# A change to a kernel

A Trainium2 kernel in raw Bass. Each change is traced through the code before it is run; then its result is given, and at the end why.

## The inputs

From the reference program:

~~~python
kernel_name = 'mk_cond_seq_d4_seqx_r2_7553a3'
~~~

The reference program's inputs, by name, type and shape:

~~~text
x: float32 [8, 512, 512]
cond_256: float32 [8, 128]
L0_cond_norm_w: float32 [512, 128]
L0_cond_up_w: float32 [4096, 512]
L0_cond_down_w: float32 [512, 2048]
L1_cond_Wd: float32 [128, 512]
L1_cond_bd: float32 [128]
L1_cond_Wu: float32 [512, 128]
L1_cond_bu: float32 [512]
L1_cond_Wdd: float32 [65536, 128]
L1_cond_bdd: float32 [65536]
L1_cond_Wdu: float32 [65536, 128]
L1_cond_bdu: float32 [65536]
L2_cond_weight: float32 [512]
L2_cond_bias: float32 [512]
L2_cond_lin_w: float32 [512, 128]
L2_cond_lin_b: float32 [512]
L3_cond_attn_gamma_w: float32 [512, 128]
L3_cond_attn_beta_w: float32 [512, 128]
L3_cond_W_q: float32 [512, 512]
L3_cond_W_k: float32 [512, 512]
L3_cond_W_v: float32 [512, 512]
L3_cond_W_o: float32 [512, 512]
L3_cond_attn_alpha_w: float32 [512, 128]
L3_cond_ffn_gamma_w: float32 [512, 128]
L3_cond_ffn_beta_w: float32 [512, 128]
L3_cond_gate_w: float32 [2048, 512]
L3_cond_hidden_w: float32 [2048, 512]
L3_cond_out_w: float32 [512, 2048]
L3_cond_out_b: float32 [512]
L3_cond_ffn_alpha_w: float32 [512, 128]
~~~

## The kernel

This version passes the check below. Parts that the changes do not touch are left out, as marked.

~~~python
from contextlib import ExitStack
import concourse.bass as bass
from concourse import mybir
F32 = mybir.dt.float32
F16 = mybir.dt.float16
BF16 = mybir.dt.bfloat16
ALU = mybir.AluOpType
ACT = mybir.ActivationFunctionType
AX = mybir.AxisListType
P = 128
NB, S, D = 8, 512, 512
C = D // P
FF = 2048
NJ = FF // P
NH, DH = 16, 32
BN = 128
PIECE = 2048
UP_PIECES = 8
DOWN_PIECES = 4
RING = 4
# ... lines 21 to 28 stand in the diff
HY_PER_BATCH = HY_BLOCKS // NB
HY_CHUNKS = HY_PER_BATCH // HY_CHUNK
HY_USES = HY_CHUNKS // RING
HY_BANK = S // (2 * NB)
HY_HALF = HY_PER_BATCH // 2
assert HY_CHUNKS == NJ == UP_HALVES
# ... lines 35 to 39 left out
ROUND = 12582912.0
MAX_SCALE = 64.0
SCORE_SCALE = (NH / D) ** 0.5
G_SCALE = 16.0
assert G_SCALE == W_SCALE
FFN_RING = 2
# ... lines 46 to 49 left out
SQUARE_SLOTS = [7, 11]
SCALE_SLOTS = [10, 14]
HIGH_SLOT = 16
PREP_SLOTS = [0, 1, 2, 3, 4, 6, 9, 10, 13, 14]
# ... lines 54 to 59 stand in the diff
PV_LINB, PV_W, PV_B, PV_BU, PV_OUTB = range(5)
def layer0(nc, t, dram):
    with ExitStack() as ctx:
        def sb(name, shape, dt=F32):
            return ctx.enter_context(nc.sbuf_tensor(name, shape, dt))
        def sem(name):
            return ctx.enter_context(nc.semaphore(name))
        up_hi = sb("up_hi", [P, NJ, C, 2 * P], F16)
        up_lo = sb("up_lo", [P, NJ, C, 2 * P], F16)
        down_q = sb("down_q", [P, NJ, D], BF16)
        ring = sb("ring", [P, RING, HALF])
# ... lines 71 to 73 left out
        x_res = sb("x_res", [P, C, S])
# ... lines 75 to 86 left out
        hyw_hi = sb("hyw_hi", [P, 2, HALF], F16)
        hyw_lo = sb("hyw_lo", [P, 2, HALF], F16)
# ... lines 89 to 92 left out
        abs_sum = sb("abs_sum", [P, DOWN_HALVES])
        abs_tot = sb("abs_tot", [P, 1])
        w_mean = sb("w_mean", [P, 1])
        w_scale = sb("w_scale", [P, 1])
        w_mean127 = sb("w_mean127", [P, 1])
        ps_u = ctx.enter_context(nc.psum_tensor("ps_u", [P, 4, S], F32))
        ps_hy = ctx.enter_context(nc.psum_tensor("ps_hy", [P, 2, S], F32))
        ps_d = ctx.enter_context(nc.psum_tensor("ps_d", [P, S], F32))
# ... lines 101 to 105 left out
        ring_in = [sem(f"ring_in{s}") for s in range(RING)]
        piece_act = sem("piece_act")
        piece_dve = sem("piece_dve")
        consts_set = sem("consts_set")
        cond_split = sem("cond_split")
# ... lines 111 to 118 stand in the diff
        sumsq_ready = sem("sumsq_ready")
        sumsq_done = sem("sumsq_done")
        sqrt_done = sem("sqrt_done")
        rstd_ready = sem("rstd_ready")
# ... lines 123 to 138 left out
        y_ready = sem("y_ready")
        y_stored = sem("y_stored")
        hyw_hi_done = sem("hyw_hi_done")
        hyw_done = sem("hyw_done")
# ... lines 143 to 148 stand in the diff
            @block.sync
            def _(sp):
                sp.dma_start(condw, dram["cond_w"]).then_inc(condw_in, 16)
                sp.dma_start(cond[:], dram["cond"]).then_inc(condw_in, 16)
                sp.dma_start(x_next[:], dram["x"][0]).then_inc(x_next_in, 16)
# ... lines 154 to 170 stand in the diff
                    sp.dma_start(ring[:, k % RING, :],
                                 dram["hyper"][(HY_CHUNKS // 2) * p + k // 2, :, (k % 2) * HALF:(k % 2 + 1) * HALF])\
                        .then_inc(ring_in[k % RING], 16)
                def store_hyper(p, i):
                    sp.wait_ge(hy_copied, 4 * p + (2 * i + 2))
                    sp.dma_start(dram["hyper_out"][p, i], hy_out[:, i, :, :]).then_inc(hy_stored[i], 16)
                def store_y(p):
                    sp.wait_ge(y_ready, C * p + C)
                    sp.dma_start(dram["y"][p], x_res[:]).then_inc(y_stored, 16)
                def batch(b, last):
                    p = b - 1
                    if not (isinstance(b, int) and b == 1):
                        store_y(b - 2)
                        sp.wait_ge(y_stored, 16 * b + (-16))
                    sp.dma_start(x_res[:], dram["x"][p]).then_inc(x_res_in, 16)
                    if not last:
                        sp.wait_ge(h0_ready, C * b + C)
                        sp.dma_start(x_next[:], dram["x"][b + 1]).then_inc(x_next_in, 16)
                    for k in range(RING, HY_CHUNKS):
                        load_hyper(p, k)
                        if k == 13:
                            store_hyper(p, 0)
                    for k in range(RING):
# ... lines 194 to 200 stand in the diff
                batch(NB - 1, True)
                batch_tail = NB - 1
                store_y(NB - 2)
                sp.wait_ge(y_stored, 16 * (NB - 1))
                sp.dma_start(x_res[:], dram["x"][batch_tail]).then_inc(x_res_in, 16)
                for k in range(RING, HY_CHUNKS):
# ... lines 207 to 212 left out
                    sp.wait_ge(hy_stored[i], 16 * NB)
            @block.gpsimd
            def _(pool):
                nc.gpsimd.memset(t["ones"][:], 1.0).then_inc(consts_set, 1)
# ... lines 217 to 237 stand in the diff
                for i in range(8):
                    for c in range(C):
                        last = nc.tensor.matmul(ps_hy[:, 0, (C * i + c) * NB:(C * i + c + 1) * NB],
                                                condw[:, i, c * P:(c + 1) * P], cond[:], start=True, stop=True)
                last.then_inc(cond_done, 1)
                def sum_squares(n):
                    pe.wait_ge(sumsq_ready, n + 1)
                    nc.tensor.matmul(ps_sq[:], t["ones"][:], sumsq[:], start=True, stop=True)\
                        .then_inc(sumsq_done, 1)
                def hyper(p, k):
                    pe.wait_ge(hyw_done, HY_CHUNKS * p + (k + 1))
                    if k % 4 == 0 and not (isinstance(p, int) and p == 0 and k < 8):
                        pe.wait_ge(hy_copied, 4 * p + (k // 4 - 1))
                    for m in range(HY_CHUNK):
# ... lines 252 to 254 left out
                        nc.tensor.matmul(out, hyw_hi[:, k % 2, w], cond_hl[:], start=True, stop=False)
                        mm = nc.tensor.matmul(out, hyw_lo[:, k % 2, w], cond_h0[:], start=False, stop=True)
                    mm.then_inc(hy_mm, 1)
                def spread(p):
                    pe.wait_ge(max_col_ready, p + 1)
                    if not (isinstance(p, int) and p == 0):
                        pe.wait_ge(y_part, C * p)
                    for bank, col in ((ps_d, inv_col), (ps_sq, max_col)):
                        for k in range(4):
                            mm = nc.tensor.matmul(bank[:, k * P:(k + 1) * P],
                                                  col[:, k:k + 1].broadcast_to((P, P)), t["ident"][:],
                                                  start=True, stop=True)
# ... lines 267 to 272 stand in the diff
                    for j in range(NJ):
                        mm = nc.tensor.matmul(ps_d[:], down_q[:, j, c * P:(c + 1) * P], q[:, j, :],
                                              start=(j == 0), stop=(j == NJ - 1))
# ... lines 276 to 282 left out
                def batch(b, last):
                    first = isinstance(b, int) and b == 0
                    for j in range(NJ):
                        if first:
                            pe.wait_ge(piece_dve, j + 1)
                        if j >= 2:
                            pe.wait_ge(h_done, NJ * b + (j - 1))
                        elif not first:
# ... lines 291 to 302 left out
                        if not first:
                            if j == 0:
                                spread(b - 1)
                            else:
                                hyper(b - 1, j - 1)
                            if j in DOWN_SLOTS:
# ... lines 309 to 332 stand in the diff
                batch(NB - 1, True)
                spread(NB - 1)
                for k in range(HY_CHUNKS):
                    hyper(NB - 1, k)
                pe.wait_ge(h_done, NJ * NB)
                for j in range(NJ):
                    if j % 4 == 0:
                        pe.wait_ge(q_ready, 4 * (NB - 1) + j // 4 + 1)
                    for c in range(C):
                        mm = nc.tensor.matmul(ps_u[:, c, :], down_q[:, j, c * P:(c + 1) * P], q[:, j, :],
# ... lines 343 to 346 left out
            def _(act):
                def squares(n):
                    act.wait_ge(x_next_in, 16 * n + 16)
                    for c in range(C):
                        if c < 2:
                            if not (isinstance(n, int) and n == 0):
# ... lines 353 to 356 left out
                def high_parts(n):
                    if not (isinstance(n, int) and n == 0):
# ... lines 359 to 362 left out
                def root(n):
                    act.wait_ge(sumsq_done, n + 1)
                    if not (isinstance(n, int) and n == 0):
                        act.wait_ge(h0_ready, C * n)
                    nc.scalar.activation(rstd[:], ps_sq[:], ACT.Sqrt, bias=t["eps6"][:], scale=1.0 / D)\
                        .then_inc(sqrt_done, 1)
                def piece(n):
                    act.wait_ge(ring_in[n % RING], 16 * (n // RING + 1))
                    nc.scalar.activation(up_hi[:, n, :, :].rearrange("p c f -> p (c f)"),
                                         ring[:, n % RING, :], ACT.Copy, scale=UP_SCALE).then_inc(piece_act, 1)
                def hyper_high(p, k):
                    act.wait_ge(ring_in[k % RING], (16 * HY_USES) * p + 16 * (SETUP_USES + k // RING + 1))
                    if not (isinstance(p, int) and p == 0 and k < 2):
# ... lines 376 to 387 stand in the diff
                squares(0)
                act.wait_ge(cond_done, 1)
                nc.scalar.activation(t["cn"][:].rearrange("p i c b -> p (i c b)"), ps_hy[:, 0, 0:8 * C * NB],
# ... lines 391 to 393 left out
                for c in range(C):
                    nc.scalar.activation(t["tar"][:, c, :], t["cn"][:, CN_LIN, c, :], ACT.Tanh,
                                         bias=t["pvec"][:, PV_LINB, c:c + 1]).then_inc(cond_out, 1)
                root(0)
                piece(0)
                high_parts(0)
                for n in range(1, AHEAD):
                    piece(n)
                def batch(b, last):
                    first = isinstance(b, int) and b == 0
                    for j in range(NJ):
                        act.wait_ge(up_done, NJ * b + (j + 1))
                        if j >= 2:
                            act.wait_ge(h_done, NJ * b + (j - 1))
                        elif not first:
# ... lines 409 to 420 stand in the diff
                            hyper_high(b - 1, j)
                        if j == 11 and not last:
                            squares(b + 1)
                        if j == 13 and not last:
                            root(b + 1)
                    if not last:
                        high_parts(b + 1)
                batch(0, False)
                batch(1, False)
                with act.Fori(2, NB - 1) as b:
                    batch(b, False)
# ... lines 432 to 436 left out
            def _(dve):
                def add_squares(n):
                    dve.wait_ge(square_done, C * n + 2)
                    if not (isinstance(n, int) and n == 0):
                        dve.wait_ge(sumsq_done, n)
                    nc.vector.tensor_tensor(sumsq[:], tmp[:, 0, :], tmp[:, 1, :], ALU.add).then_inc(square_used, 2)
                    for c in range(2, C):
                        dve.wait_ge(square_done, C * n + (c + 1))
                        dve.wait_ge(square_used, C * n + c)
                        nc.vector.tensor_tensor(sumsq[:], sumsq[:], tmp[:, c % 2, :], ALU.add)\
                            .then_inc(square_used, 1)
                    dve.wait_ge(square_used, C * n + C)
                    dve.sem_inc(sumsq_ready, 1)
                def normalise(n):
                    dve.wait_ge(sqrt_done, n + 1)
                    nc.vector.reciprocal(rstd[:], rstd[:]).then_inc(rstd_ready, 1)
                    dve.wait_ge(rstd_ready, n + 1)
                    for c in range(C):
                        nc.vector.scalar_tensor_tensor(out=x_next[:, c, :], in0=x_next[:, c, :],
                                                       scalar=t["cn"][:, CN_NORM, c, bass.ds(n, 1)],
                                                       in1=rstd[:], op0=ALU.mult, op1=ALU.mult)\
# ... lines 458 to 463 left out
                def piece(n):
                    dve.wait_ge(piece_act, n + 1)
                    nc.vector.scalar_tensor_tensor(out=up_lo[:, n, :, :].rearrange("p c f -> p (c f)"),
# ... lines 467 to 477 stand in the diff
                                                   scalar=HW_SCALE, in1=hyw_hi[:, k % 2, :],
                                                   op0=ALU.mult, op1=ALU.subtract).then_inc(hyw_done, 1)
                def hyper_out(p, i):
                    dve.wait_ge(hy_mm, HY_CHUNKS * p + (4 * i + 4))
                    if not (isinstance(p, int) and p == 0):
                        dve.wait_ge(hy_stored[i // 2], 16 * p)
                    first = (i % 2) * HY_BANK
                    nc.vector.tensor_reduce(hy_out[:, i // 2, :, first:first + HY_BANK],
                                            ps_hy[:, i % 2, :].rearrange("p (m k b) -> p b m k", k=2, b=NB),
                                            AX.X, ALU.add).then_inc(hy_copied, 1)
                def track_max(b, g):
                    first, end = MAX_GROUPS[g], MAX_GROUPS[g + 1]
# ... lines 490 to 492 left out
                    nc.vector.tensor_reduce(max_row[:] if g else run_max[:],
                                            h[:, first:end, :].rearrange("p j s -> p s j"), AX.X, ALU.max,
                                            apply_absolute_value=True).then_inc(max_step, 1)
# ... lines 496 to 498 left out
                def max_columns(b):
                    dve.wait_ge(max_turned, b + 1)
                    nc.vector.tensor_reduce(max_col[:], ps_sq[:].rearrange("p (k s) -> p k s", k=4), AX.X, ALU.max)\
# ... lines 502 to 505 left out
                    nc.vector.reciprocal(inv_col[:], max_col[:]).then_inc(max_col_ready, 1)
                def quantise(p, g):
                    part = h[:, 4 * g:4 * g + 4, :]
                    if g == 0:
                        dve.wait_ge(max_spread, p + 1)
                        if not (isinstance(p, int) and p == 0):
                            dve.wait_ge(down_done, C * p)
                    nc.vector.scalar_tensor_tensor(out=part, in0=part, scalar=127.0,
                                                   in1=ps_d[:].unsqueeze(1).broadcast_to((P, 4, S)),
                                                   op0=ALU.mult, op1=ALU.mult).then_inc(scaled, 1)
                    dve.wait_ge(scaled, 4 * p + (g + 1))
                    nc.vector.tensor_scalar(q[:, 4 * g:4 * g + 4, :], part, ROUND, ROUND,
                                            ALU.add, ALU.subtract).then_inc(q_ready, 1)
                def y_chunk(p, c, src):
# ... lines 520 to 525 left out
                    nc.vector.scalar_tensor_tensor(out=y_tmp[:], in0=src, scalar=w_mean127[:],
                                                   in1=y_max[:], op0=ALU.mult, op1=ALU.mult).then_inc(y_part, 1)
                    dve.wait_ge(y_part, C * p + (c + 1))
                    nc.vector.tensor_tensor(x_res[:, c, :], y_tmp[:], x_res[:, c, :], ALU.add).then_inc(y_ready, 1)
                dve.wait_ge(cond_split, 1)
                nc.vector.scalar_tensor_tensor(out=cond_hl[:, NB:2 * NB], in0=cond[:], scalar=HC_SCALE,
                                               in1=cond_hl[:, 0:NB], op0=ALU.mult, op1=ALU.subtract)\
# ... lines 533 to 539 left out
                nc.vector.tensor_scalar(cn[:, CN_NORM], cn[:, CN_NORM], 1.0, ACT_SCALE, ALU.add, ALU.mult)\
                    .then_inc(derived, 1)
                nc.vector.tensor_tensor(t["w2"][:], pv[:, PV_W, :], pv[:, PV_W, :], ALU.mult).then_inc(derived, 1)
                nc.vector.tensor_tensor(t["tar"][:], t["tar"][:], row(PV_B), ALU.add).then_inc(derived, 1)
                dve.wait_ge(derived, 3)
                nc.vector.tensor_tensor(t["tar"][:], t["tar"][:], row(PV_W), ALU.mult).then_inc(derived, 1)
                dve.wait_ge(derived, 4)
                nc.vector.tensor_tensor(t["tar"][:], t["tar"][:], row(PV_B), ALU.add).then_inc(derived, 1)
                nc.vector.tensor_scalar(cn[:, CN_AA], cn[:, CN_AA], 1.0 / W_SCALE, None, ALU.mult).then_inc(derived, 1)
                nc.vector.tensor_tensor(t["outb"][:], cn[:, CN_FA], row(PV_OUTB), ALU.mult).then_inc(derived, 1)
                dve.wait_ge(derived, 7)
                nc.vector.tensor_copy(t["ident16"][:], t["ident"][:]).then_inc(derived, 1)
                nc.vector.scalar_tensor_tensor(out=t["base"][:], in0=base_b, scalar=0.1, in1=t["base"][:],
                                               op0=ALU.mult, op1=ALU.add).then_inc(derived, 1)
                dve.wait_ge(derived, 9)
                piece(0)
                normalise(0)
                low_parts(0)
                for n in range(1, AHEAD):
                    piece(n)
                def batch(b, last):
                    first = isinstance(b, int) and b == 0
                    for j in range(NJ):
                        if not first and j in QUANT_SLOTS:
                            quantise(b - 1, QUANT_SLOTS.index(j))
                        dve.wait_ge(gelu_done, NJ * b + (j + 1))
                        if not first and j % 4 == 0:
                            dve.wait_ge(q_ready, 4 * b + (j // 4 - 3))
# ... lines 568 to 573 stand in the diff
                        else:
                            hyper_low(b - 1, j)
                            if j in (5, 9, 13):
                                hyper_out(b - 1, (j - 5) // 4)
                            if j - 1 in DOWN_SLOTS:
                                y_chunk(b - 1, DOWN_SLOTS.index(j - 1), ps_d[:])
                        if j in MAX_GROUPS[1:-1]:
                            track_max(b, MAX_GROUPS.index(j) - 1)
                        if j == 11 and not last:
# ... lines 583 to 607 stand in the diff
                batch(0, False)
                batch(1, False)
                with dve.Fori(2, NB - 1) as b:
                    batch(b, False)
# ... lines 612 to 621 left out
def layers123(nc, t, dram):
    with ExitStack() as ctx:
        def sb(name, shape, dt=F32):
            return ctx.enter_context(nc.sbuf_tensor(name, shape, dt))
        def sem(name):
            return ctx.enter_context(nc.semaphore(name))
        w_hi = sb("w_hi", [P, 4, C, D], F16)
        w_lo = sb("w_lo", [P, 4, C, D], F16)
# ... lines 630 to 638 left out
        wb = sb("wb", [P, 2, D])
# ... lines 640 to 655 left out
        ps_s = ctx.enter_context(nc.psum_tensor("ps_s", [P, 4, S], F32))
# ... lines 657 to 716 left out
        with nc.Block() as block:
            @block.sync
            def _(sp):
                sp.dma_start(xa[:], dram["y"][0]).then_inc(x1_in, 16)
                sp.dma_start(raw[:], dram["hyper_out"][:, :, :, 0, :].rearrange("a i p m -> p (a i) m"))\
                    .then_inc(raw_in, 16)
                def store_residual(n):
                    sp.wait_ge(a_part, C * n + C)
                    sp.dma_start(dram["x3"][n], xa[:]).then_inc(x3_stored, 16)
# ... lines 726 to 733 left out
                for i in range(4):
                    if i >= 2:
                        sp.wait_ge(w_lo_done, i - 1)
                    sp.dma_start(prob[:, i % 2, :, :], dram["w_attn"][i]).then_inc(w_in[i % 2], 16)
# ... lines 738 to 740 left out
                def batch(b, last):
                    if not (isinstance(b, int) and b == 0):
                        sp.wait_ge(x4_stored, 16 * b)
                    sp.dma_start(xr[:], dram["x3"][b]).then_inc(xr_in, 16)
# ... lines 745 to 756 left out
                    sp.dma_start(dram["x4"][b], xr[:]).then_inc(x4_stored, 16)
# ... lines 758 to 763 left out
            def _(pool):
                nc.gpsimd.memset(mean[:], 1.0 / D).then_inc(presets, 1)
# ... lines 766 to 769 left out
                def add_chunks(n, k):
                    if k == 0:
                        src = xa
                        pool.wait_ge(x2_done, C * n + C)
                    else:
                        src = sq
                        pool.wait_ge(sq_done, 2 * n + k)
                    nc.gpsimd.tensor_tensor(pair[:], src[:, 0:2, :], src[:, 2:4, :], ALU.add).then_inc(pair_done, 1)
                    pool.wait_ge(pair_done, 3 * n + k + 1)
                    nc.gpsimd.tensor_tensor(total[:], pair[:, 0, :], pair[:, 1, :], ALU.add).then_inc(total_ready, 1)
                def normalise(b, g):
# ... lines 781 to 784 left out
                    nc.gpsimd.tensor_tensor(n[:, 0, :], n[:, 0, :], n[:, 1, :], ALU.add).then_inc(nrm_step, 1)
                    pool.wait_ge(nrm_inv, C * b + g + 1)
                    pool.wait_ge(nrm_step, 12 * b + 3 * g + 1)
                    nc.gpsimd.tensor_tensor(n[:, 0, :], n[:, 0, :], n[:, 2, :], ALU.mult).then_inc(nrm_step, 1)
# ... lines 789 to 938 left out
            def _(act):
                def relu(n):
                    act.wait_ge(prep_mm, PREP_STEPS * n + 1)
                    nc.scalar.activation(dn[:], ps_m[:], ACT.Relu, bias=t["bd"][:]).then_inc(dn_done, 1)
                    act.wait_ge(dn_done, n + 1)
                    act.sem_inc(m_free, 1)
# ... lines 945 to 950 left out
                def root(n, k):
# ... lines 952 to 955 left out
                    act.sem_inc(m_free, 1)
# ... lines 957 to 959 left out
                def project(n):
# ... lines 961 to 963 left out
                    for m in range(12):
                        act.wait_ge(qkv_mm, 12 * n + m + 1)
                        if m < 8:
                            dst, src = halves[:, 2 * (m // 4), m % 4, :], ps_s[:, m % 4, :]
                        else:
                            dst = vs[:, m % 4, :, 0:DH]
                            src = ps_s[:, m % 4, :].rearrange("p (h d) -> p h d", d=DH)
                        nc.scalar.activation(dst, src, ACT.Copy, scale=1.0 / W_SCALE).then_inc(qkv_hi, 1)
# ... lines 972 to 986 left out
                def batch(b, last):
                    if not last:
                        act.wait_ge(x3_stored, 16 * b + 16)
                        act.dma_start(xa[:], dram["y"][b + 1]).then_inc(x1_in, 16)
# ... lines 991 to 993 left out
                    for i in range(NH + 3):
# ... lines 995 to 1020 left out
                        if i < NH:
# ... lines 1022 to 1025 left out
                            act.sem_inc(m_free, 1)
# ... lines 1027 to 1043 left out
            def _(dve):
                def adapter_weights(n):
# ... lines 1046 to 1048 left out
                    nc.vector.scalar_tensor_tensor(out=wb[:].rearrange("p a d -> p (a d)"),
# ... lines 1050 to 1052 left out
                                                   op0=ALU.mult, op1=ALU.add).then_inc(wb_done, 1)
                def adapter_out(n, c):
                    dve.wait_ge(prep_mm, PREP_STEPS * n + c + 2)
                    nc.vector.scalar_tensor_tensor(out=xa[:, c, :], in0=ps_m[:], scalar=t["pvec"][:, PV_BU, c:c + 1],
                                                   in1=xa[:, c, :], op0=ALU.add, op1=ALU.add).then_inc(x2_done, 1)
                    dve.wait_ge(x2_done, C * n + c + 1)
                    dve.sem_inc(m_free, 1)
                def centre(n):
# ... lines 1061 to 1065 left out
                    dve.sem_inc(m_free, 1)
                def inverse(n, k):
# ... lines 1068 to 1070 left out
                    nc.vector.reciprocal(invert_col[:], root_col[:]).then_inc(inv_done, 1)
                def scale_by_inverse(n, k):
# ... lines 1073 to 1077 left out
                    dve.sem_inc(m_free, 1)
                def condition(n, k):
                    dst = xa if k == 0 else sq
                    for c in range(C):
                        if k == 0:
                            scale, bias = t["w2"][:, c:c + 1], t["tar"][:, c, bass.ds(n, 1)]
                        else:
                            scale, bias = t["cn"][:, CN_AG, c, bass.ds(n, 1)], t["cn"][:, CN_AB, c, bass.ds(n, 1)]
                        nc.vector.tensor_scalar(dst[:, c, :], dst[:, c, :], scale, bias, ALU.mult, ALU.add)\
                            .then_inc(x3_part if k == 0 else a_part, 1)
                    if k == 0:
                        dve.wait_ge(x3_part, C * n + C)
                        dve.sem_inc(x3_done, 1)
# ... lines 1091 to 1093 left out
                def project(n):
                    for m in range(12):
                        dve.wait_ge(qkv_hi, 12 * n + m + 1)
                        src = ps_s[:, m % 4, :]
                        if m < 8:
                            dst, hi = halves[:, 2 * (m // 4) + 1, m % 4, :], halves[:, 2 * (m // 4), m % 4, :]
                        else:
                            dst, hi = vs[:, m % 4, :, DH:2 * DH], vs[:, m % 4, :, 0:DH]
                            src = src.rearrange("p (h d) -> p h d", d=DH)
                        nc.vector.scalar_tensor_tensor(out=dst, in0=src, scalar=1.0 / W_SCALE, in1=hi,
                                                       op0=ALU.mult, op1=ALU.subtract).then_inc(qkv_lo, 1)
# ... lines 1105 to 1108 left out
                def o_low(b, g):
# ... lines 1110 to 1113 left out
                    dve.sem_inc(o_done, 1)
# ... lines 1115 to 1129 left out
                def batch(b, last):
                    for i in range(NH + 2):
                        if i < NH:
                            for f in range(2):
# ... lines 1134 to 1136 left out
                                nc.vector.tensor_reduce(q_max[:, 2 * f:2 * f + 2], ps_s[:, 2 * f:2 * f + 2, :],
                                                        AX.X, ALU.max).then_inc(max_half, 1)
# ... lines 1139 to 1144 left out
                            nc.vector.scalar_tensor_tensor(out=neg_max[:, :, 1], in0=q_max[:],
                                                           scalar=-1.0 / MAX_SCALE, in1=neg_max[:, :, 0],
                                                           op0=ALU.mult, op1=ALU.subtract).then_inc(neg_ready, 1)
# ... lines 1148 to 1191 left out
def layer3_ffn(nc, t, dram):
    with ExitStack() as ctx:
        def sb(name, shape, dt=F32):
            return ctx.enter_context(nc.sbuf_tensor(name, shape, dt))
        def sem(name):
            return ctx.enter_context(nc.semaphore(name))
# ... lines 1198 to 1201 left out
        ring = sb("ring_c", [P, FFN_RING, PIECE])
        x_next = sb("x_next_c", [P, C, S])
        x_res = sb("x_res_c", [P, C, S])
# ... lines 1205 to 1216 left out
        ring_in = [sem(f"ring_in_c{s}") for s in range(FFN_RING)]
# ... lines 1218 to 1240 left out
        with nc.Block() as block:
            @block.sync
            def _(sp):
                sp.dma_start(x_next[:], dram["x4"][0]).then_inc(x_next_in, 16)
                for n in range(FFN_PIECES):
                    if n >= FFN_RING:
                        sp.wait_ge(piece_lo, n - FFN_RING + 1)
                    src = dram["gate_hidden"][n] if n < UP_PIECES else dram["out_w"][n - UP_PIECES]
                    sp.dma_start(ring[:, n % FFN_RING, :], src).then_inc(ring_in[n % FFN_RING], 16)
                def batch(b, last):
                    if not (isinstance(b, int) and b == 0):
                        sp.wait_ge(y_stored, 16 * b)
                    sp.dma_start(x_res[:], dram["x4"][b]).then_inc(x_res_in, 16)
                    if not last:
                        sp.wait_ge(f_ready, C * b + C)
                        sp.dma_start(x_next[:], dram["x4"][b + 1]).then_inc(x_next_in, 16)
                    sp.wait_ge(y_ready, C * b + C)
                    sp.dma_start(dram["out"][b], x_res[:]).then_inc(y_stored, 16)
# ... lines 1259 to 1267 left out
                    nc.tensor.matmul(ps_sq[:], t["ones"][:], sumsq[:], start=True, stop=True)\
# ... lines 1269 to 1309 left out
            def _(act):
# ... lines 1311 to 1326 left out
                def piece(n):
                    act.wait_ge(ring_in[n % FFN_RING], 16 * (n // FFN_RING + 1))
# ... lines 1329 to 1362 left out
            def _(dve):
                def add_squares(n):
                    dve.wait_ge(square_done, C * n + 2)
                    nc.vector.tensor_tensor(sumsq[:], tmp[:, 0, :], tmp[:, 1, :], ALU.add).then_inc(square_used, 2)
# ... lines 1367 to 1372 left out
                    dve.sem_inc(sumsq_ready, 1)
                def normalise(n):
                    dve.wait_ge(sqrt_done, n + 1)
                    nc.vector.reciprocal(rstd[:], rstd[:]).then_inc(rstd_ready, 1)
                    dve.wait_ge(rstd_ready, n + 1)
                    for c in range(C + 1):
                        if c < C:
# ... lines 1380 to 1382 left out
                            nc.vector.tensor_tensor(part, x_next[:, c, :], rstd[:], ALU.mult).then_inc(n_done, 1)
# ... lines 1384 to 1391 left out
                def piece(n):
# ... lines 1393 to 1397 left out
                    nc.vector.scalar_tensor_tensor(out=part(gh_lo, out_lo), in0=ring[:, n % FFN_RING, :],
                                                   scalar=W_SCALE, in1=part(gh_hi, out_hi),
                                                   op0=ALU.mult, op1=ALU.subtract).then_inc(piece_lo, 1)
# ... lines 1401 to 1405 left out
                def batch(b, last):
                    for j in range(NJ + 1):
                        if j < NJ:
# ... lines 1409 to 1411 left out
                            nc.vector.scalar_tensor_tensor(out=g[:, j % 2, :], in0=ps_u[:, 2 * (j % 2), :],
                                                           scalar=1.0 / (W_SCALE * G_SCALE), in1=silu[:, j % 2, :],
                                                           op0=ALU.mult, op1=ALU.mult).then_inc(g_done, 1)
# ... lines 1415 to 1421 left out
                    for c in range(C):
                        nc.vector.tensor_scalar(x_res[:, c, :], x_res[:, c, :], t["outb"][:, c, bass.ds(b, 1)], None,
                                                ALU.add).then_inc(bias_added, 1)
# ... lines 1425 to 1436 left out
INPUTS = ["x", "cond", "ident", "cond_w", "pvec", "bd", "base_w", "base_b", "up", "down", "hyper",
          "w_attn", "gate_hidden", "out_w"]
def program(nc, ins, out):
    dram = dict(zip(INPUTS, ins))
    dram["out"] = out
    dram["y"] = nc.dram_tensor("y", [NB, P, C, S], F32, kind="Internal").ap()
    dram["x3"] = nc.dram_tensor("x3", [NB, P, C, S], F32, kind="Internal").ap()
    dram["x4"] = nc.dram_tensor("x4", [NB, P, C, S], F32, kind="Internal").ap()
    dram["hyper_out"] = nc.dram_tensor("hyper_out", [NB, 2, P, NB, HY_HALF], F32, kind="Internal").ap()
# ... lines 1446 to 1454 left out
def kernel(**a):
# ... lines 1456 to 1493 left out
    for name in INPUTS:
# ... lines 1495 to 1497 left out
        ins.append(nc.dram_tensor(f"in_{name}", v.shape, mybir.dt.from_np(v.dtype), kind="ExternalInput").ap())
# ... lines 1499 to 1503 left out
~~~

## The check

Each version is built for the chip and then run in the instruction-level simulator with its race detector on. The run must end, and the outputs must be finite and agree with the reference within bounds. A version can fail by a data race, a semaphore race, a deadlock, NaN or inf, wrong values, a read of memory that it has not written, or a refusal by the build. The simulator fills memory that was never written with NaN and refuses most reads of bytes that still belong to an earlier tile.

## Change 1, to the kernel above

~~~diff
--- before.py
+++ after.py
@@ -21,8 +21,10 @@
 HALF = PIECE // 2
 UP_HALVES = 2 * UP_PIECES
 DOWN_HALVES = 2 * DOWN_PIECES
-SETUP_HALVES = UP_HALVES + 2 * DOWN_HALVES
+SIDE = 4
+SETUP_HALVES = UP_HALVES + DOWN_HALVES - SIDE
 SETUP_USES = SETUP_HALVES // RING
+TERNARY_ORDER = [0, 1, 4, 5, 6, 7, 2, 3]
 AHEAD = 3
 HY_BLOCKS = 2 * BN * C
 HY_CHUNK = HALF // P
@@ -54,6 +56,7 @@
 NORM_SLOTS = [8, 12, 16]
 MAX_GROUPS = [0, 4, 8, 12, 15, 16]
 MAX_STEPS = 2 * (len(MAX_GROUPS) - 1) - 1
+TERNARY_SLOTS = {15: [0, 1], 16: [2, 3], 17: [4, 5], 18: [6, 7]}
 QUANT_SLOTS = [0, 2, 4, 6]
 DOWN_SLOTS = [8, 10, 12]
 CN_NORM, CN_LIN, CN_AG, CN_AB, CN_AA, CN_FG, CN_FB, CN_FA = range(8)
@@ -111,8 +114,12 @@
         cond_done = sem("cond_done")
         cond_out = sem("cond_out")
         derived = sem("derived")
+        abs_done = sem("abs_done")
         wsum = sem("wsum")
         wstep = sem("wstep")
+        side_in = sem("side_in")
+        ternary_pool = sem("ternary_pool")
+        ternary_dve = sem("ternary_dve")
         down_ready = sem("down_ready")
         square_done = sem("square_done")
         square_used = sem("square_used")
@@ -143,6 +150,12 @@
         hy_mm = sem("hy_mm")
         hy_copied = sem("hy_copied")
         hy_stored = [sem(f"hy_stored{i}") for i in range(2)]
+        minus_round = sb("minus_round", [P, 1])
+        side = [hyw_hi[:].rearrange("p k m -> p (k m)").bitcast(F32),
+                hyw_lo[:].rearrange("p k m -> p (k m)").bitcast(F32)] + \
+               [x_res[:, 2 * i:2 * i + 2, :].rearrange("p c s -> p (c s)") for i in range(2)]
+        def down_half(n):
+            return side[n] if n < SIDE else ring[:, (UP_HALVES + n - SIDE) % RING, :]
         condw = h[:, 0:8, :]
         base_b = h[:, 8:10, :]
         with nc.Block() as block:
@@ -154,17 +167,20 @@
                 for dst, src in ((t["ident"][:], "ident"), (t["pvec"][:], "pvec"), (t["bd"][:], "bd"),
                                  (t["base"][:], "base_w"), (base_b, "base_b")):
                     sp.dma_start(dst, dram[src]).then_inc(const_in, 16)
+                def half_piece(name, n):
+                    return dram[name][n // 2, :, (n % 2) * HALF:(n % 2 + 1) * HALF]
                 for n in range(SETUP_HALVES):
                     if n >= RING:
                         sp.wait_ge(piece_act, n - RING + 1)
                         sp.wait_ge(piece_dve, n - RING + 1)
-                    m = n if n < UP_HALVES else (n - UP_HALVES) % DOWN_HALVES
-                    src = dram["up" if n < UP_HALVES else "down"][m // 2, :, (m % 2) * HALF:(m % 2 + 1) * HALF]
-                    sp.dma_start(ring[:, n % RING, :], src).then_inc(ring_in[n % RING], 16)
-                    if n == UP_HALVES:
+                    sp.dma_start(ring[:, n % RING, :],
+                                 half_piece("up", n) if n < UP_HALVES else half_piece("down", n - UP_HALVES + SIDE))\
+                        .then_inc(ring_in[n % RING], 16)
+                    if n in range(6, 6 + SIDE):
+                        sp.dma_start(side[n - 6], half_piece("down", n - 6)).then_inc(side_in, 16)
+                    if n == UP_HALVES - 1:
                         sp.wait_ge(h0_ready, C)
                         sp.dma_start(x_next[:], dram["x"][1]).then_inc(x_next_in, 16)
-                sp.wait_ge(piece_dve, SETUP_HALVES)
                 def load_hyper(p, k):
                     if not (isinstance(p, int) and p == 0 and k < RING):
                         sp.wait_ge(hyw_done, HY_CHUNKS * p + (k - RING + 1))
@@ -194,7 +210,9 @@
                         load_hyper(b, k)
                     store_hyper(p, 1)
                 for k in range(RING):
+                    sp.wait_ge(down_ready, TERNARY_ORDER.index(SIDE + k) + 1)
                     load_hyper(0, k)
+                sp.wait_ge(down_ready, DOWN_HALVES)
                 batch(1, False)
                 with sp.Fori(2, NB - 1) as b:
                     batch(b, False)
@@ -217,21 +235,11 @@
                 nc.gpsimd.memset(t["eps6"][:], 1e-6).then_inc(consts_set, 1)
                 nc.gpsimd.memset(t["eps5"][:], 1e-5).then_inc(consts_set, 1)
                 nc.gpsimd.memset(cond_h0[:, NB:2 * NB], 0.0).then_inc(consts_set, 1)
+                nc.gpsimd.memset(minus_round[:], -ROUND).then_inc(consts_set, 1)
                 pool.wait_ge(wstep, 4)
-                for n in range(DOWN_HALVES):
-                    m = UP_HALVES + DOWN_HALVES + n
-                    piece = ring[:, m % RING, :]
-                    pool.wait_ge(ring_in[m % RING], 16 * (m // RING + 1))
-                    nc.gpsimd.tensor_scalar(piece, piece, w_scale[:], ROUND, ALU.mult, ALU.add)\
-                        .then_inc(down_ready, 1)
-                    pool.wait_ge(down_ready, 3 * n + 1)
-                    nc.gpsimd.tensor_scalar(piece, piece, -ROUND, 1.0, ALU.add, ALU.mult)\
-                        .then_inc(down_ready, 1)
-                    pool.wait_ge(down_ready, 3 * n + 2)
-                    nc.gpsimd.tensor_scalar(down_q[:, 2 * n:2 * n + 2, :].rearrange("p j d -> p (j d)"), piece,
-                                            1.0, -1.0, ALU.min, ALU.max).then_inc(down_ready, 1)
-                    pool.wait_ge(down_ready, 3 * n + 3)
-                    nc.gpsimd.memset(abs_tot[:], 0.0).then_inc(piece_dve, 1)
+                for n in TERNARY_ORDER:
+                    nc.gpsimd.tensor_scalar(down_half(n), down_half(n), w_scale[:], 1.0, ALU.mult, ALU.min)\
+                        .then_inc(ternary_pool, 1)
             @block.tensor
             def _(pe):
                 pe.wait_ge(condw_in, 32)
@@ -267,6 +275,8 @@
                     mm.then_inc(max_spread, 1)
                 def down(p, c):
                     if c == 0:
+                        if isinstance(p, int) and p == 0:
+                            pe.wait_ge(down_ready, DOWN_HALVES)
                         pe.wait_ge(q_ready, 4 * p + 4)
                     else:
                         pe.wait_ge(y_part, C * p + c)
@@ -309,24 +319,23 @@
                                 down(b - 1, DOWN_SLOTS.index(j))
                         if j == 13 and not last:
                             sum_squares(b + 1)
-                    if first:
-                        pe.wait_ge(wstep, 1)
-                        nc.tensor.matmul(ps_d[:, 0:1], t["ones"][:], abs_tot[:], start=True, stop=True)\
-                            .then_inc(wsum, 1)
-                    else:
+                        if first and j == 14:
+                            pe.wait_ge(wstep, 1)
+                            nc.tensor.matmul(ps_d[:, 0:1], t["ones"][:], abs_tot[:], start=True, stop=True)\
+                                .then_inc(wsum, 1)
+                    if not first:
                         hyper(b - 1, NJ - 1)
                         down(b - 1, C - 1)
                     if not last:
                         pe.wait_ge(sqrt_done, b + 2)
                     turn(b)
-                pe.wait_ge(consts_set, 4)
+                pe.wait_ge(consts_set, 5)
                 sum_squares(0)
                 pe.wait_ge(cond_out, 1)
                 pe.wait_ge(const_in, 80)
                 pe.wait_ge(cond_split, 3)
                 batch(0, False)
                 pe.wait_ge(wstep, 2)
-                pe.wait_ge(down_ready, 3 * DOWN_HALVES)
                 batch(1, False)
                 with pe.Fori(2, NB - 1) as b:
                     batch(b, False)
@@ -376,12 +385,17 @@
                         act.wait_ge(hy_mm, HY_CHUNKS * p + (k - 1))
                     nc.scalar.activation(hyw_hi[:, k % 2, :], ring[:, k % RING, :], ACT.Copy, scale=HW_SCALE)\
                         .then_inc(hyw_hi_done, 1)
+                def ternary(i):
+                    n = TERNARY_ORDER[i]
+                    act.wait_ge(ternary_dve, i + 1)
+                    nc.scalar.activation(down_q[:, 2 * n:2 * n + 2, :].rearrange("p j d -> p (j d)"), down_half(n),
+                                         ACT.Identity, bias=minus_round[:]).then_inc(down_ready, 1)
                 def keep_max(p):
                     act.wait_ge(max_spread, p + 1)
                     if not (isinstance(p, int) and p == 0):
                         act.wait_ge(y_part, C * p)
                     nc.scalar.activation(y_max[:], ps_sq[:], ACT.Copy).then_inc(y_max_ready, 1)
-                act.wait_ge(consts_set, 4)
+                act.wait_ge(consts_set, 5)
                 act.wait_ge(condw_in, 32)
                 nc.scalar.activation(cond_hl[:, 0:NB], cond[:], ACT.Copy, scale=HC_SCALE).then_inc(cond_split, 1)
                 nc.scalar.activation(cond_h0[:, 0:NB], cond[:], ACT.Copy, scale=HC_SCALE).then_inc(cond_split, 1)
@@ -409,12 +423,12 @@
                             act.wait_ge(h_done, NJ * b)
                         nc.scalar.activation(gelu[:, j % 2, :], ps_u[:, 2 * (j % 2) + 1, :], ACT.Gelu,
                                              scale=1.0 / (UP_SCALE * ACT_SCALE)).then_inc(gelu_done, 1)
+                        if first or isinstance(b, int) and b == 1:
+                            for i in TERNARY_SLOTS.get(b * NJ + j, []):
+                                ternary(i)
                         if first:
                             if j + AHEAD < UP_HALVES:
                                 piece(j + AHEAD)
-                            if j + AHEAD == UP_HALVES:
-                                act.wait_ge(piece_act, UP_HALVES)
-                                act.sem_inc(piece_act, 2 * DOWN_HALVES)
                         else:
                             if j == 0:
                                 keep_max(b - 1)
@@ -467,11 +481,26 @@
                                                    in0=ring[:, n % RING, :], scalar=UP_SCALE,
                                                    in1=up_hi[:, n, :, :].rearrange("p c f -> p (c f)"),
                                                    op0=ALU.mult, op1=ALU.subtract).then_inc(piece_dve, 1)
-                def abs_piece(n):
-                    m = UP_HALVES + n
-                    dve.wait_ge(ring_in[m % RING], 16 * (m // RING + 1))
-                    nc.vector.tensor_reduce(abs_sum[:, n:n + 1], ring[:, m % RING, :], AX.X, ALU.add,
-                                            apply_absolute_value=True).then_inc(piece_dve, 1)
+                def abs_half(n):
+                    m = UP_HALVES + n - SIDE
+                    if n < SIDE:
+                        dve.wait_ge(side_in, 16 * SIDE)
+                    else:
+                        dve.wait_ge(ring_in[m % RING], 16 * (m // RING + 1))
+                    nc.vector.tensor_reduce(abs_sum[:, n:n + 1], down_half(n), AX.X, ALU.add,
+                                            apply_absolute_value=True).then_inc(abs_done, 1)
+                def down_scale():
+                    dve.wait_ge(wsum, 1)
+                    nc.vector.tensor_scalar(w_mean[:], ps_d[:, 0:1], 1.0 / (FF * D), 1e-5, ALU.mult, ALU.max)\
+                        .then_inc(wstep, 1)
+                    dve.wait_ge(wstep, 2)
+                    nc.vector.tensor_scalar(w_mean127[:], w_mean[:], 1.0 / 127.0, None, ALU.mult).then_inc(wstep, 1)
+                    nc.vector.reciprocal(w_scale[:], w_mean[:]).then_inc(wstep, 1)
+                    dve.wait_ge(wstep, 4)
+                def ternary(i):
+                    half = down_half(TERNARY_ORDER[i])
+                    dve.wait_ge(ternary_pool, i + 1)
+                    nc.vector.tensor_scalar(half, half, -1.0, ROUND, ALU.max, ALU.add).then_inc(ternary_dve, 1)
                 def hyper_low(p, k):
                     dve.wait_ge(hyw_hi_done, HY_CHUNKS * p + (k + 1))
                     nc.vector.scalar_tensor_tensor(out=hyw_lo[:, k % 2, :], in0=ring[:, k % RING, :],
@@ -568,6 +597,9 @@
                         nc.vector.scalar_tensor_tensor(out=h[:, j, :], in0=ps_u[:, 2 * (j % 2), :],
                                                        scalar=1.0 / (UP_SCALE * ACT_SCALE), in1=gelu[:, j % 2, :],
                                                        op0=ALU.mult, op1=ALU.mult).then_inc(h_done, 1)
+                        if first or isinstance(b, int) and b == 1:
+                            for i in TERNARY_SLOTS.get(b * NJ + j, []):
+                                ternary(i)
                         if first:
                             if j + AHEAD < UP_HALVES:
                                 piece(j + AHEAD)
@@ -583,25 +615,20 @@
                             add_squares(b + 1)
                         if j == 13 and not last:
                             normalise(b + 1)
-                        if first and j >= NJ - 2:
-                            for n in range(4):
-                                abs_piece(4 * (j - NJ + 2) + n)
+                        if first:
+                            if 9 <= j < 9 + SIDE:
+                                abs_half(j - 9)
+                            if j == 13:
+                                for n in range(SIDE, DOWN_HALVES):
+                                    abs_half(n)
+                                dve.wait_ge(abs_done, DOWN_HALVES)
+                                nc.vector.tensor_reduce(abs_tot[:], abs_sum[:], AX.X, ALU.add).then_inc(wstep, 1)
+                            if j == 14:
+                                down_scale()
                     track_max(b, len(MAX_GROUPS) - 2)
-                    if first:
-                        dve.wait_ge(piece_dve, UP_HALVES + DOWN_HALVES)
-                        nc.vector.tensor_reduce(abs_tot[:], abs_sum[:], AX.X, ALU.add).then_inc(wstep, 1)
                     if not last:
                         low_parts(b + 1)
-                    if first:
-                        dve.wait_ge(wsum, 1)
-                        nc.vector.tensor_scalar(w_mean[:], ps_d[:, 0:1], 1.0 / (FF * D), 1e-5, ALU.mult, ALU.max)\
-                            .then_inc(wstep, 1)
-                        dve.wait_ge(wstep, 2)
-                        nc.vector.tensor_scalar(w_mean127[:], w_mean[:], 1.0 / 127.0, None, ALU.mult)\
-                            .then_inc(wstep, 1)
-                        nc.vector.reciprocal(w_scale[:], w_mean[:]).then_inc(wstep, 1)
-                        dve.wait_ge(wstep, 4)
-                    else:
+                    if not first:
                         hyper_out(b - 1, 3)
                         y_chunk(b - 1, C - 1, ps_d[:])
                     max_columns(b)
~~~

### Trace

1. The hunks in order.
 - Constants: SIDE=4, SETUP_HALVES=16+8-4=20, SETUP_USES=5, TERNARY_ORDER.
 - TERNARY_SLOTS, keyed by b*NJ+j.
 - New semaphores abs_done, side_in, ternary_pool, ternary_dve.
 - `minus_round`; `side` views over hyw_hi, hyw_lo, x_res; `down_half`.
 - SP: one pass over the down halves, four into `side`, a moved x_next load, `piece_dve` wait removed.
 - SP: hyper loads and batch(1) gated on down_ready.
 - Pool: fifth constant, scaling and min only.
 - PE: down_ready wait in `down`, ones-matmul moved to j==14, consts_set 5, old down_ready wait removed.
 - ACT: `ternary`, bulk piece_act increment removed.
 - DVE: abs_half, down_scale, ternary, all inside batches 0 and 1.

2. Shapes and indices. HALF=1024. hyw_hi is [P,2,1024] F16, 2048 halves, so the bitcast gives 1024 fp32. Each x_res view is 2*512=1024 fp32. SP loads ring n=16..19 with `half_piece("down", n - UP_HALVES + SIDE)`, halves 4..7, into slots 0..3. `down_half(4)` is ring slot (16+4-4)%4=0, and `down_half(7)` is slot 3. Side loads at n=6..9 take halves 0..3. All eight halves are loaded once, each to the place `down_half` names.

3. Ring counts. Slot 0 receives n=0,4,8,12,16: five DMAs, 80. `abs_half(4)` has m=16 and waits 16*(4+1)=80, which matches. The first hyper load is the sixth, 96, and `hyper_high(0,0)` waits 16*(5+0+1)=96. For p=1 the extra is 16*HY_USES=64, four uses, which also matches. side_in gets four DMAs and the only wait is 16*4=64, the full count, so no partial sum can satisfy it.

4. Could SP block in setup? n=15 needs piece_act and piece_dve at 12: pieces 0..11, issued by j=8. It then waits `h0_ready, C`, fed by normalise(0)/low_parts(0) before batch 0. x[1] is needed by `squares(1)` at j=11 on ACT, and SP is there after j=8. n=19 needs 16, reached with piece(15) at j=12. No later SP wait asks piece_act or piece_dve for more than 16, so dropping `act.sem_inc(piece_act, 2 * DOWN_HALVES)` and Pool's piece_dve increments starves no printed wait.

5. The j=13/14 chain on DVE. At j=9..12 it reduces halves 0..3; the side DMAs were issued by n=9, which needs only six pieces. At j=13, after normalise(1), it reduces 4..7, waits abs_done 8, and writes abs_tot with wstep 1. PE at j=14 issues its up matmuls, then waits wstep 1. Is there a cycle? DVE j=13 needs sqrt_done 2, hence ACT root(1) at j=13, hence PE sum_squares(1) at j==13, hence DVE add_squares(1) at j==11. Every link lies before PE's j=14 wait. DVE j=14 then needs gelu_done 15 from PE's j=14 up matmuls, which are ahead of PE's wstep wait, and then wsum 1. No cycle.

6. ps_d. The ones-matmul writes column 0; DVE reads it after wsum. The next printed PE writer is spread(0) in batch 1, and `pe.wait_ge(wstep, 2)` still precedes batch(1), with wstep 2 attached to that DVE read. Bank sharing is ordered.

7. Pool's first access. It waits wstep 4, which `reciprocal(w_scale...)` reaches. DVE had waited all ring_in and side_in counts and abs_done 8 before wstep 1, so Pool is ordered after both the DMAs and the reduces. Its eight instructions touch distinct halves, so the cross-core hazard between consecutive Pool instructions named by the Trainium skill's GPSIMD page needs a shared buffer that does not exist here. No operand is in PSUM.

8. Arithmetic. Pool: min(w*s,1). DVE: max with -1, add ROUND. ACT: Identity with bias -ROUND. ROUND is 1.5*2^23, so storing the sum as fp32 rounds to an integer; clipping before rounding equals rounding before clipping for integer bounds. The ScalarE page gives one fused multiply-add, and the subtraction is exact: -1, 0 or 1, exact in BF16. Identity is among the filler functions at a 1 ULP budget; its result on so large an input should be exact because the difference after the affine is what enters the table.

9. `minus_round` is Pool's fifth increment; ACT waits `consts_set, 5` before anything. The order of increments on Pool is ones, eps6, eps5, cond_h0, minus_round: 5. Written before read.

10. The ternary handoff. Index i: Pool increments to i+1, DVE waits i+1, ACT waits ternary_dve i+1, down_ready becomes i+1. Each semaphore has one producing engine. Slots 15, 16, 17, 18 fall at batch 0 j=15 and batch 1 j=0,1,2, covering i=0..7 once. In the Fori b is not an int and `first` is false, so nothing is emitted; b=7 also fails `b == 1`.

11. Deadlock at slot 15: ACT ternary(0) waits on DVE ternary(0), issued after h j=15, which needs gelu_done 16; ACT issued that gelu before its ternary. DVE low_parts(1) needs ACT high_parts(1), after ACT's ternary(1), whose DVE half is already behind. Slot 16: DVE first runs quantise(0,0), needing max_spread 1 from PE spread(0), which needs max_col_ready 1 from the end of DVE batch 0. It needs nothing of ACT past ternary(2). Then gelu_done 17, already issued by ACT ahead of ternary(2). It proceeds.

12. Reuse of the ring by hyper loads. For k=0..3 SP waits TERNARY_ORDER.index(4+k)+1 = 3,4,5,6. Half 4 sits in slot 0 and is i=2, so down_ready 3 means ACT's read of it ended. Slots 1..3 likewise. ACT j=0 of batch 1 runs ternary(2),(3), then keep_max(0), then hyper_high(0,0), which needs down_ready 3: already issued. At j=1 it needs 4, at j=2 it needs 5, at j=3 it needs 6; ternary(4),(5) are at j=1. No cycle.

13. Is hyw_hi overwritten while half 0 is live? `hyper_high(0,0)` writes hyw_hi after ring_in[0] reaches 96, from a DMA SP issued after down_ready 3. That covers ternary(0) reading hyw_hi and ternary(1) reading hyw_lo. DVE `hyper_low(0,0)` writes hyw_lo after hyw_hi_done 1, so it follows the same chain. Closed without relying on queue order.

14. x_res holds halves 2 and 3, i=6 and 7. `sp.wait_ge(down_ready, DOWN_HALVES)` precedes batch(1), whose x_res DMA is the first other printed writer. ACT reaches ternary(6),(7) at j=2 after hyper_high(0,1), which needs only down_ready 4. Then hyper_high(0,2) needs hy_mm 1, from PE hyper(0,0) at j=1 of batch 1. SP's ring k=4 load for ACT j=4 comes after down_ready 8 and h0_ready 8, both earlier events.

15. down_q. PE's first reader is down(0,0) at j=8 of batch 1, now behind `pe.wait_ge(down_ready, DOWN_HALVES)` for int p==0; c=1..3 follow on PE. All eight activations have finished by then, and w_mean127 is ready at wstep 4.

16. Space and legality. minus_round adds one fp32 per partition; four semaphores are added, and the full count cannot be formed from printed lines. The bitcast and AP handling rest on the builder.

17. Weighing: no fault is found. The riskiest access is hyper_high(0,0) and hyper_low(0,0) overwriting hyw_hi/hyw_lo where down halves 0 and 1 lived; `sp.wait_ge(down_ready, TERNARY_ORDER.index(SIDE + k) + 1)` closes it. The forecast is that the version passes.

Verdict before the run: it passes the check (chance of passing: 88 in 100).

### Result

The version passed the check.

## Why change 1 passed

A near version deadlocked:

~~~text
DeadlockException: Deadlock detected!
simulate(): machine quiescent with 55 timeline(s) still parked — deadlock:
  core 0 I-1000: parked on SemWait { wait: SyncWait { sync_type: semaphore, id: 147, ant_name: Some("hyw_done"), wait_mode: sem_ge_imm, wait_value: Some(1), wait_reg: None }, receive_overhead_ns: 29 }
  core 0 I-1018: parked on DeviceA
~~~

From that version to this one:

~~~diff
--- before.py
+++ after.py
@@ -424,4 +424,7 @@
                         nc.scalar.activation(gelu[:, j % 2, :], ps_u[:, 2 * (j % 2) + 1, :], ACT.Gelu,
                                              scale=1.0 / (UP_SCALE * ACT_SCALE)).then_inc(gelu_done, 1)
+                        if first or isinstance(b, int) and b == 1:
+                            for i in TERNARY_SLOTS.get(b * NJ + j, []):
+                                ternary(i)
                         if first:
                             if j + AHEAD < UP_HALVES:
@@ -435,7 +438,4 @@
                         if j == 13 and not last:
                             root(b + 1)
-                        if first or isinstance(b, int) and b == 1:
-                            for i in TERNARY_SLOTS.get(b * NJ + j, []):
-                                ternary(i)
                     if not last:
                         high_parts(b + 1)
@@ -598,4 +598,7 @@
                                                        scalar=1.0 / (UP_SCALE * ACT_SCALE), in1=gelu[:, j % 2, :],
                                                        op0=ALU.mult, op1=ALU.mult).then_inc(h_done, 1)
+                        if first or isinstance(b, int) and b == 1:
+                            for i in TERNARY_SLOTS.get(b * NJ + j, []):
+                                ternary(i)
                         if first:
                             if j + AHEAD < UP_HALVES:
@@ -623,7 +626,4 @@
                             if j == 14:
                                 down_scale()
-                        if first or isinstance(b, int) and b == 1:
-                            for i in TERNARY_SLOTS.get(b * NJ + j, []):
-                                ternary(i)
                     track_max(b, len(MAX_GROUPS) - 2)
                     if not last:
~~~

The placement of `ternary(i)` within a slot could most easily have broken the kernel. The rule is from the code: an in-order queue must not wait for a load that depends on its own later instruction.

SP waits `TERNARY_ORDER.index(SIDE + k) + 1` on down_ready before `load_hyper(0, k)`, which is 3 for k=0. ACT's ternary(2) supplies that third increment, in slot 16, batch 1 j=0. In that same slot `hyper_high(0,0)` waits ring_in[0] at 96, which only that load can bring. Here ACT issues ternary(2) and ternary(3) right after the gelu, ahead of `hyper_high(b - 1, j)`. DVE issues its halves ahead of `hyper_low(b - 1, j)`.

The near version had both calls at the end of the slot. ACT stopped in hyper_high(0,0) with ternary(2) behind it. SP held the load, and DVE stopped on hyw_hi_done 1. The message shows a wait on hyw_done for 1, which is what `pe.wait_ge(hyw_done, HY_CHUNKS * p + (k + 1))` gives for PE's hyper(0,0). The other parked waits are cut off, so the ACT, SP and DVE links come from the code. Moving the call on only one engine was not run, but by the code either late call closes a cycle.

On a chip. No chip run of this version is shown, and a pass in the simulator leaves that open.

The trace in hindsight. The forecast was right. Step 12 decided it: it puts ternary(2) and ternary(3) before keep_max and hyper_high(0,0) on ACT, and recounts SP's waits as 3, 4, 5, 6. Step 11 carries DVE to its slot 16 ternary but never sets that call against `hyper_low`, the DVE half of the same risk. Step 17 names the reuse of hyw_hi and hyw_lo as riskiest, while the near version failed by issue order. 

Step 8 guessed that Identity "should be exact", and step 16 left space and the bitcast open; the pass settles space and the bitcast for the build and the simulator only, and of Identity it shows only that the simulated outputs agree within the check's bounds. Steps 5, 6 and 11 partly rest on left-out PE and ACT lines.

To carry over. When a buffer's refill is gated on a consumer's increment, check on each in-order engine queue that the instructions leading to that increment are issued before that queue's first wait that depends on the refill, even inside one loop slot.
